# A change to a kernel

A Trainium2 kernel in raw Bass. Each change is traced through the code before it is run; then its result is given, and at the end why.

## The inputs

From the reference program:

~~~python
kernel_name = 'mk_gnn_ffn_d2_gnn_r16_5592f5'
~~~

The reference program's inputs, by name, type and shape:

~~~text
x: float32 [3125, 256]
src: int32 [103125]
dst: int32 [103125]
L0_gnn_W: float32 [4, 64, 256]
L0_gnn_att: float32 [4, 128]
L0_ffn_sW1: float32 [256, 256]
L0_ffn_sb1: float32 [256]
L0_ffn_sW2: float32 [256, 128]
L0_ffn_sb2: float32 [128]
L0_ffn_sW3: float32 [128, 256]
L0_ffn_sb3: float32 [256]
L0_ffn_eW1: float32 [4, 256, 128]
L0_ffn_eb1: float32 [4, 128]
L0_ffn_eW2: float32 [4, 128, 64]
L0_ffn_eb2: float32 [4, 64]
L0_ffn_eW3: float32 [4, 64, 256]
L0_ffn_eb3: float32 [4, 256]
L0_ffn_gW: float32 [256, 4]
L0_ffn_gb: float32 [4]
L1_gnn_W1: float32 [256, 256]
L1_gnn_b1: float32 [256]
L1_gnn_W2: float32 [256, 256]
L1_gnn_b2: float32 [256]
L1_gnn_a: float32 [1]
L1_ffn_attention_mask: float32 [8, 1, 1, 256]
L1_ffn_wr: float32 [256, 1]
L1_ffn_br: float32 [1]
L1_ffn_w1: float32 [256, 1024]
L1_ffn_b1: float32 [1024]
L1_ffn_w2: float32 [1024, 256]
L1_ffn_b2: float32 [256]
~~~

## The kernel

This version passes the check below. Parts that the changes do not touch are left out, as marked.

~~~python
import concourse.bass as bass
from concourse import mybir
from contextlib import ExitStack, contextmanager
FP32 = mybir.dt.float32
BF16 = mybir.dt.bfloat16
FP32R = mybir.dt.float32r
I32 = mybir.dt.int32
ALU = mybir.AluOpType
ACT = mybir.ActivationFunctionType
AXX = mybir.AxisListType.X
N = 3125
P = 125
T = N // P
U = 5
F = 256
KF = F // 128
HEADS = 4
DH = F // HEADS
E = 103125
ROW = E // P
# ... lines 21 to 23 left out
WIN = 256
# ... lines 25 to 30 left out
QB = U * P
# ... lines 32 to 35 left out
D1 = DH + 1
W3 = 3 * D1
# ... lines 38 to 40 left out
MASK_SCALE = 2.0 ** 80
SPLIT = ((0, 112), (112, P))
# ... lines 43 to 48 left out
        def sb(name, shape, dt):
            return ctx.enter_context(nc.sbuf_tensor(name, shape, dt))
        def pb(name, shape, dt):
            return ctx.enter_context(nc.psum_tensor(name, shape, dt))
        def sem(name):
            sems.append(ctx.enter_context(nc.semaphore(name)))
            return sems[-1]
# ... lines 56 to 59 left out
                def _(sp):
                    for s in sems:
                        sp.sem_clear(s)
def batch_stats(v, X, st, mv, MV, i):
    for u in range(U):
        v.bn_stats(out=st[:, u, :], in_=X[:, bass.ds(i * U + u, 1), :].rearrange("p a f -> p (a f)"))
    v.drain()
    for u in range(U):
        v.bn_aggr(out=mv[:, u, :], in_=st[:, u, :])
    v.drain()
    v.tensor_copy(MV[:, bass.ds(i * U, U), :], mv[:, :, :])
    v.drain()
# ... lines 72 to 74 left out
def normalize_batch(v, X, H, MV, rstd, i, hready, t_ready, dve, first):
    for u in range(U):
# ... lines 77 to 79 left out
        v.tensor_scalar(H[:, u, :], X[:, bass.ds(t, 1), :].rearrange("p a f -> p (a f)"),
                        MV[:, bass.ds(t, 1), 0:1].rearrange("p a b -> p (a b)"),
                        rstd[:, bass.ds(t, 1)], ALU.subtract, ALU.mult).then_inc(hready, 1)
# ... lines 83 to 88 left out
            def _(pool):
                g = nc.gpsimd
                g.memset(k.ident[:, :], 0.0)
                g.memset(k.ones[:, :], 1.0)
                g.iota(iota_int[:, :], pattern=[[1, P]], base=0, channel_multiplier=0)
                g.drain()
                g.affine_select(out=k.ident[:, :], in_=k.ident[:, :], compare_op=ALU.not_equal, fill=1.0,
                                base=0, pattern=[[-1, 128]], channel_multiplier=1)
                g.tensor_copy(k.iota_row[:, :], iota_int[:, :])
                g.drain()
                g.tensor_copy(k.ident_bf[:, :], k.ident[:, :])
                g.drain()
def copy_transposed(act, a, ps_t, HT, t_ready, product_ready, ht_ready):
    def batch(i, first):
        for b, tiles in enumerate(BANKS):
# ... lines 104 to 107 left out
            a.activation(HT[:, :, tiles[0] * P:(tiles[0] + n) * P].rearrange("p q (u c) -> p u q c", c=P),
                         ps_t[:, b, 0:n * KF * P].rearrange("p (u q c) -> p u q c", u=n, c=P), ACT.Copy).then_inc(ht_ready, 1)
# ... lines 110 to 112 left out
def transpose_batch(pe, t_, k, H, ps_t, h_ready, ht_ready, t_ready, i, first):
    for b, tiles in enumerate(BANKS):
        if not first:
            pe.wait_ge(ht_ready, 3 * (i - 1) + b + 1)
        pe.wait_ge(h_ready, U * i + tiles[-1] + 1)
# ... lines 118 to 122 left out
def edges_and_projection_phase(k):
    nc = k.nc
    v, a, t_, g = nc.vector, nc.scalar, nc.tensor, nc.gpsimd
    NB = 2 * U
    with scope(nc) as (sb, pb, sem):
        X = k.arena[0:P, 2 * NB * ROW:2 * NB * ROW + 2 * T * F].bitcast(FP32).rearrange("p (t f) -> p t f", t=T)
        H = sb("h_batch", [P, U, F], FP32)
        HT = sb("hT_batch", [128, KF, QB], FP32)
        w_rows = sb("w_rows", [128, KF, F], FP32)
        wT = sb("wT", [128, KF, F], FP32)
        att_b = sb("att_b", [P, 2, HEADS, DH], FP32)
        st = sb("bn_st", [P, U, 6], FP32)
        mv = sb("bn_mv", [P, U, 2], FP32)
        MV = sb("bn_all", [P, T, 2], FP32)
        std = sb("std", [P, T], FP32)
        rstd = sb("rstd", [P, T], FP32)
        eps = sb("eps", [P, 1], FP32)
# ... lines 140 to 145 stand in the diff
        diag8 = sb("es_diag8", [2 * HEADS, 2 * HEADS], FP32)
        limits = sb("es_limits", [P, 2, HEADS], FP32)
        wide = sb("es_wide", [P, HEADS], FP32)
        wide1 = sb("es_wide1", [P, 1], FP32)
        ps_t = pb("ps_t", [128, 3, 512], FP32)
# ... lines 151 to 158 left out
        es_done, esT_psum, esT_done, es_stored = sem("es_done"), sem("esT_psum"), sem("esT_done"), sem("es_stored")
# ... lines 160 to 180 left out
        rows = k.arena[0:P, 0:2 * NB * ROW].bitcast(I32).rearrange("p (n c) -> p n c", n=NB)
# ... lines 182 to 195 left out
        lo = sb("lo", [P, U, WIN], FP32)
# ... lines 197 to 204 left out
        with nc.Block() as block:
            @block.sync
            def _(sp):
                for lo_, hi_ in SPLIT:
                    sp.dma_start(dst_i[lo_:hi_, :], k.dst.rearrange("(p c) -> p c", p=P)[lo_:hi_]).then_inc(loaded, 16)
                    sp.dma_start(src_i[lo_:hi_, :], k.src.rearrange("(p c) -> p c", p=P)[lo_:hi_]).then_inc(loaded, 16)
                for lo_, hi_ in ((0, 112), (112, P - 1)):
                    sp.dma_start(nxt_i[lo_:hi_, :], k.dst[1:1 + (P - 1) * ROW].rearrange("(p c) -> p c", c=ROW)[lo_:hi_]).then_inc(loaded, 16)
                sp.dma_start(nxt_i[P - 1:P, 0:ROW - 1], k.dst[E - ROW + 1:E].rearrange("(p c) -> p c", p=1)).then_inc(loaded, 16)
                sp.dma_start(nxt_i[P - 1:P, ROW - 1:ROW], k.dst[E - 1:E].rearrange("(p c) -> p c", p=1)).then_inc(loaded, 16)
                for lo_, hi_ in SPLIT:
                    sp.dma_start(X[lo_:hi_, :, :], k.x.rearrange("(t p) f -> p t f", p=P)[lo_:hi_]).then_inc(x_loaded, 16)
                sp.dma_start(w_rows[:, :, :],
                             k.L0_gnn_W.rearrange("h o i -> (h o) i").rearrange("(q r) i -> r q i", r=128)).then_inc(w_loaded, 16)
                for j in range(2):
                    sp.dma_start(att_b[:, j, :, :],
                                 k.L0_gnn_att[:, j * DH:(j + 1) * DH].unsqueeze(0).to_broadcast([P, HEADS, DH])).then_inc(att_loaded, 16)
# ... lines 222 to 224 left out
                for lo_, hi_ in SPLIT:
                    sp.dma_start(flat[0:E].rearrange("(p c) -> p c", p=P)[lo_:hi_], key[lo_:hi_, :]).then_inc(key_stored, 16)
                sp.dma_start(flat[E:SROWS * SEG].rearrange("(p c) -> p c", p=1), pad[:, :]).then_inc(key_stored, 16)
                with sp.Fori(0, U) as i:
                    sp.wait_ge(zs_ready, i + 1)
                    for u in range(U):
                        for lo_, hi_ in SPLIT:
                            sp.dma_start(k.z_dram[:, bass.ds(i * U + u, 1), lo_:hi_, :].rearrange("h a p c -> p (a h) c"),
# ... lines 233 to 240 stand in the diff
            def _(pool):
                g.iota(thr_i[:, 0:U], pattern=[[G * P, U]], base=0, channel_multiplier=G)
                g.iota(thr_i[:, U:NB], pattern=[[G * P, U]], base=G, channel_multiplier=G)
                g.iota(low_i[:, :], pattern=[[P, U]], base=0, channel_multiplier=1)
# ... lines 245 to 252 left out
                for j in range(NB):
                    g.indirect_dma_start(out=rows[:, j, :], out_offset=None, in_=k.dst.rearrange("(p c) -> p c", p=P),
                                         in_offset=bass.IndirectOffsetOnAxis(ap=row_i[:, j:j + 1], axis=0)).then_inc(rows_in, 16)
                pool.wait_ge(seg_ready, 1)
                pool.wait_ge(key_stored, 48)
                for j in range(U):
                    for s in range(NSEG):
                        g.indirect_dma_start(out=win[:, j, s * SEG:(s + 1) * SEG], out_offset=None, in_=k.key_dram,
                                             in_offset=bass.IndirectOffsetOnAxis(ap=seg_i[:, j, s:s + 1], axis=0)).then_inc(win_in, 16)
            @block.vector
            def _(dve):
# ... lines 264 to 271 left out
                v.nop().then_inc(key_ready, 1)
# ... lines 273 to 287 left out
                dve.sem_inc(z_free, 3)
                dve.wait_ge(x_loaded, 32)
                layernorm_stats(nc, dve, v, X, st, mv, MV)
                v.nop().then_inc(stats_done, 1)
# ... lines 292 to 323 left out
                def logits(i):
# ... lines 325 to 332 left out
                    v.nop().then_inc(zs_ready, 1)
                    for u in range(U):
                        for j in range(2):
                            v.tensor_tensor(out=prod[:, u, j, :, :], in0=z[:, u, :, 0:DH], in1=att_b[:, j, :, :], op=ALU.mult)
                    v.drain()
                    v.tensor_reduce(out=ered[:, :, :, :].rearrange("p u j h -> p (u j h)"),
                                    in_=prod[:, :, :, :, :].rearrange("p u j h o -> p (u j h) o"), axis=AXX, op=ALU.add)
                    v.drain()
                    v.tensor_copy(k.es[:, bass.ds(i * U, U), :], ered[:, :, 0, :])
                    v.tensor_copy(k.ed[:, bass.ds(i * U, U), :], ered[:, :, 1, :])
                    v.drain()
                normalize_batch(v, X, H, MV, rstd, 0, h_ready, t_ready, dve, True)
                with dve.Fori(1, U) as i:
# ... lines 346 to 352 stand in the diff
                v.tensor_scalar(ends[:, 1, :], ends[:, 1, :], -1.0, None, ALU.mult)
                v.drain().then_inc(ends_done, 1)
                dve.wait_ge(ends_psum, 1)
                v.tensor_reduce(out=ends8[:, :], in_=ps_w[0:2 * HEADS, 0, 0:P], axis=AXX, op=ALU.max)
                v.drain()
                v.tensor_scalar(diag8[:, :], k.ident[0:2 * HEADS, 0:2 * HEADS], ends8[:, 0:1], None, ALU.mult)
# ... lines 359 to 373 left out
                v.nop().then_inc(cut_ready, 1)
# ... lines 375 to 377 left out
            def _(act):
                act.sem_inc(zs_free, 32 * U)
                act.wait_ge(wt_psum, 1)
                a.activation(wT[:, :, :], ps_w[:, :, :], ACT.Copy)
                a.drain().then_inc(wt_ready, 1)
                act.wait_ge(stats_done, 1)
                a.activation(std[:, :], MV[:, :, 1], ACT.Sqrt, bias=eps[:, 0:1])
                a.drain().then_inc(std_done, 1)
                copy_transposed(act, a, ps_t, HT, t_ready, z_ready, ht_ready)
                act.wait_ge(esT_psum, 1)
                a.activation(esT[:, :, :].rearrange("r j p -> r (j p)"), ps_t[0:HEADS * T, 0, 0:2 * P], ACT.Copy)
                a.drain().then_inc(esT_done, 1)
            @block.tensor
            def _(pe):
# ... lines 392 to 404 left out
                def products(i):
                    for b, tiles in enumerate(BANKS):
                        pe.wait_ge(ht_ready, 3 * i + b + 1)
                        pe.wait_ge(z_free, 3 * i + b + 1)
                        for s, u in enumerate(tiles):
# ... lines 410 to 413 left out
                transpose_batch(pe, t_, k, H, ps_t, h_ready, ht_ready, t_ready, 0, True)
                with pe.Fori(1, U) as i:
                    transpose_batch(pe, t_, k, H, ps_t, h_ready, ht_ready, t_ready, i, False)
                    products(i - 1)
# ... lines 418 to 424 stand in the diff
                pe.wait_ge(diag_done, 1)
                t_.matmul(ps_w[0:P, 0, 0:2 * HEADS], k.ones[0:2 * HEADS, 0:P], diag8[:, :], start=True, stop=True)
                t_.drain().then_inc(limits_psum, 1)
                pe.wait_ge(cut_ready, 1)
                pe.wait_ge(esT_done, 1)
                transpose_cuts(t_, k, rq, lo, ps_q, ps_l)
                t_.drain().then_inc(cut_psum, 1)
def cut_keys(nc, v, low, win, rel, rq_i, rq, lo):
    for j in range(U):
        v.scalar_tensor_tensor(out=rel[:, j, :], in0=low[:, j:j + 1].to_broadcast([P, WIN]), scalar=-float(G * N),
# ... lines 435 to 451 left out
    for cut, ps in ((k.rowG, ps_q), (k.colG, ps_l)):
# ... lines 453 to 463 left out
NTB = (T + TQ - 1) // TQ
def zparts(k):
    return k.arena[:, :].rearrange("p (t h e c d) -> p t h e c d", t=T, h=HEADS, e=2, c=3)
def count_phase(k):
    nc = k.nc
    v, a, t_ = nc.vector, nc.scalar, nc.tensor
    with scope(nc) as (sb, pb, sem):
# ... lines 471 to 483 left out
        ps = pb("ps_hist", [128, 3, 2, 512], FP32)
# ... lines 485 to 489 left out
        with nc.Block() as block:
# ... lines 491 to 520 left out
            def _(pool):
                g = nc.gpsimd
                pool.wait_ge(exps_done, 1)
                with pool.Fori(0, T) as t:
# ... lines 525 to 527 left out
                    part = [zparts(k)[:, bass.ds(t, 1), :, :, c, :].rearrange("p a h e c -> p (a h) e c") for c in range(3)]
# ... lines 529 to 625 left out
def more_windows_phase(k, r):
    nc = k.nc
    v, t_, g = nc.vector, nc.tensor, nc.gpsimd
    with scope(nc) as (sb, pb, sem):
# ... lines 630 to 639 left out
        lo = sb("w_lo", [P, U, WIN], FP32)
# ... lines 641 to 645 left out
            def _(pool):
                g.iota(low_i[:, :], pattern=[[P, U]], base=0, channel_multiplier=1)
                g.iota(off_i[:, :, :], pattern=[[0, U], [1, NSEG]], base=0, channel_multiplier=0)
                g.drain()
                g.tensor_copy(low[:, :], low_i[:, :])
                g.tensor_copy(off[:, :, :], off_i[:, :, :])
                g.drain().then_inc(consts, 1)
                pool.wait_ge(seg_ready, 1)
                for j in range(U):
                    for s in range(NSEG):
                        g.indirect_dma_start(out=win[:, j, s * SEG:(s + 1) * SEG], out_offset=None, in_=k.key_dram,
                                             in_offset=bass.IndirectOffsetOnAxis(ap=seg_i[:, j, s:s + 1], axis=0)).then_inc(k.more_in, 16)
            @block.vector
            def _(dve):
                dve.wait_ge(consts, 1)
                v.tensor_scalar(k.base[:, :], k.base[:, :], float(NSEG), None, ALU.add)
                v.drain()
                v.tensor_tensor(out=seg_f[:, :, :], in0=off[:, :, :], in1=k.base[:, :].unsqueeze(2).to_broadcast([P, U, NSEG]), op=ALU.add)
                v.drain()
                v.tensor_scalar(seg_i[:, :, :], seg_f[:, :, :], float(SROWS - 1), None, ALU.min)
                v.drain().then_inc(seg_ready, 1)
                dve.wait_ge(k.more_in, 16 * U * NSEG * r)
                cut_keys(nc, v, low, win, rel, rq_i, rq, lo)
                v.nop().then_inc(cut_ready, 1)
                dve.wait_ge(cut_psum, 1)
                copy_cuts(v, k, ps_q, ps_l)
            @block.tensor
            def _(pe):
                pe.wait_ge(cut_ready, 1)
                transpose_cuts(t_, k, rq, lo, ps_q, ps_l)
                t_.drain().then_inc(cut_psum, 1)
# ... lines 677 to 683 left out
            def _(dve):
                nc.vector.memset(zero[:, :], 0.0)
                nc.vector.drain().then_inc(zero_set, 1)
            @block.sync
            def _(sp):
                sp.wait_ge(zero_set, 1)
                with sp.Fori(0, T) as t:
                    sp.dma_start(k.counts_low[bass.ds(t * P, P), :], zero[:, :]).then_inc(cleared, 16)
                sp.wait_ge(cleared, 16 * T)
def more_counts_phase(k):
    nc = k.nc
    v, t_ = nc.vector, nc.tensor
    with scope(nc) as (sb, pb, sem):
# ... lines 697 to 702 left out
        ps = pb("m_ps", [128, 2, 512], FP32)
# ... lines 704 to 708 left out
            def _(sp):
                sp.sem_inc(stored, 32)
                with sp.Fori(0, T) as i:
                    sp.wait_ge(stored, 32 * (i + 1))
                    sp.dma_start(high[:, :, :], tile(k.counts, i)).then_inc(in_done, 16)
                    sp.dma_start(low[:, :, :], tile(k.counts_low, i)).then_inc(in_done, 16)
                    sp.wait_ge(sum_done, i + 1)
                    sp.dma_start(tile(k.counts, i), high[:, :, :]).then_inc(stored, 16)
                    sp.dma_start(tile(k.counts_low, i), low[:, :, :]).then_inc(stored, 16)
                sp.wait_ge(stored, 32 * (T + 1))
# ... lines 719 to 745 left out
            def _(pe):
                with pe.Fori(0, T) as i:
                    for u in range(U):
                        pe.wait_ge(hot_done, U * i + u + 1)
                        for b, groups in enumerate(HB):
                            for s, gg in enumerate(groups):
                                for c in range(2):
                                    last = t_.matmul(ps[0:P, b, s * P:(s + 1) * P], col_hot[:, gg, :, c], row_hot[:, gg, :, c],
                                                     start=(c == 0), stop=(c == 1))
                        last.then_inc(hist_done, 1)
def transpose_counts_phase(k, name, counts, countsT, with_max):
    nc = k.nc
    v, t_ = nc.vector, nc.tensor
    with scope(nc) as (sb, pb, sem):
# ... lines 760 to 764 left out
        ps = pb(name + "ps", [128, NTB, 512], FP32)
# ... lines 766 to 770 left out
            def _(sp):
                sp.sem_inc(stored, 16)
                if with_max:
                    for h in range(HEADS):
                        sp.dma_start(es_row[:, h, :].rearrange("q (t p) -> q t p", p=P),
                                     k.es_dram[:, h, :].unsqueeze(0).to_broadcast([P, T, P])).then_inc(es_loaded, 16)
                with sp.Fori(0, T) as i:
                    sp.wait_ge(stored, 16 * (i + 1))
                    sp.dma_start(tile[:, :, :], counts.rearrange("(t p) d -> p t d", p=P)[:, :, bass.ds(i * P, P)]).then_inc(tile_in, 16)
                    sp.wait_ge(tr_done, i + 1)
                    sp.dma_start(countsT[bass.ds(i * P, P), :], tr[:, :]).then_inc(stored, 16)
                sp.wait_ge(stored, 16 * (T + 1))
            @block.tensor
            def _(pe):
                with pe.Fori(0, T) as i:
                    pe.wait_ge(tile_in, 16 * (i + 1))
                    for t in range(T):
                        last = t_.matmul(ps[0:P, t // TQ, (t % TQ) * P:(t % TQ + 1) * P], tile[:, t, :], k.ident_bf[0:P, 0:P],
                                         start=True, stop=True)
                    last.then_inc(tr_psum, 1)
# ... lines 791 to 814 left out
def gat_attend_phase(k, name, planes):
    nc = k.nc
    v, a, t_ = nc.vector, nc.scalar, nc.tensor
    TT = T * len(planes)
    RC, R1, R2 = 2, 3, 2
    NC = (N + 511) // 512
    NR = (T + 6) // 7
    with scope(nc) as (sb, pb, sem):
        ec = sb(name + "edge_max", [P, T, HEADS], FP32)
        has = sb(name + "has_edge", [P, T, HEADS], FP32)
        rows = sb(name + "row_terms", [P, 2, HEADS, T], FP32)
# ... lines 826 to 828 left out
        cnt = k.arena[0:P, 10 * N:(10 + RC) * N].rearrange("p (r n) -> p r n", r=RC)
# ... lines 830 to 832 left out
        sums = k.arena[0:D1, 8 * N:10 * N].bitcast(FP32)
        ps = pb(name + "ps_sums", [128, NC, 512], FP32)
        ps_t = pb(name + "ps_back", [128, 512], FP32)
# ... lines 836 to 839 left out
        exp_done, e2_free, w_done, pv_done = sem(name + "exp_done"), sem(name + "e2_free"), sem(name + "w_done"), sem(name + "pv_done")
        head_out, back_psum, back_out = sem(name + "head_out"), sem(name + "back_psum"), sem(name + "back_out")
        act_passed = sem(name + "act_passed")
        uses = [sum(1 for x in range(TT) if x % RC == s) for s in range(RC)]
        with nc.Block() as block:
# ... lines 845 to 896 left out
            def _(act):
# ... lines 898 to 912 left out
                def head(h, first):
# ... lines 914 to 919 left out
                    act.sem_inc(act_passed, 1)
                    for t in range(TT):
                        if t == 2 and not first:
                            head_sums(h - 1)
                        act.wait_ge(pv_done, TT * h + t + 1 - last_use(t, R1, TT) + TT)
                        act.sem_inc(act_passed, 1)
                        a.activation(e1[:, t % R1, :], row_b[:, bass.ds(h % 2, 1), 0, :].rearrange("p a n -> p (a n)"), ACT.Exp,
                                     bias=es_now[:, 0, t % T:t % T + 1]).then_inc(exp_done, 1)
                        act.wait_ge(e2_free, TT * h + t + 1 - last_use(t, R2, TT) + TT)
                        act.sem_inc(act_passed, 1)
                        a.activation(e2[:, t % R2, :], row_b[:, bass.ds(h % 2, 1), 1, :].rearrange("p a n -> p (a n)"), ACT.Exp,
                                     bias=es_now[:, 1, t % T:t % T + 1]).then_inc(exp_done, 1)
# ... lines 932 to 936 left out
            def _(pe):
# ... lines 938 to 949 left out
                def head(h, first):
                    for t in range(TT):
# ... lines 952 to 960 left out
                        last.then_inc(pv_done, 1)
# ... lines 962 to 968 left out
def gat_finish_phase(k):
    nc = k.nc
    v = nc.vector
    with scope(nc) as (sb, pb, sem):
        den = sb("den", [P, HEADS, T], FP32)
        st = sb("fin_bn_st", [P, U, 6], FP32)
        mv = sb("fin_bn_mv", [P, U, 2], FP32)
        x_in = sem("x_in_again")
        with nc.Block() as block:
            @block.sync
            def _(sp):
                sp.dma_start(k.X[:, :, :], k.x.rearrange("(t p) f -> p t f", p=P)).then_inc(x_in, 16)
            @block.vector
            def _(dve):
                v.tensor_scalar(den[:, :, :], k.acc[:, :, :, DH], 1e-16, None, ALU.max)
                v.drain()
                v.reciprocal(den[:, :, :], den[:, :, :])
                v.drain()
                for h in range(HEADS):
                    v.tensor_tensor(out=k.acc[:, h, :, 0:DH], in0=k.acc[:, h, :, 0:DH],
                                    in1=den[:, h, :].unsqueeze(2).to_broadcast([P, T, DH]), op=ALU.mult)
                v.drain()
                dve.wait_ge(x_in, 16)
                for h in range(HEADS):
                    v.tensor_tensor(out=k.X[:, :, h * DH:(h + 1) * DH], in0=k.X[:, :, h * DH:(h + 1) * DH],
# ... lines 994 to 1179 stand in the diff
    return ap.rearrange("(p a) -> p a", a=1)
def moe_phase(k):
    nc = k.nc
    v, a, t_ = nc.vector, nc.scalar, nc.tensor
    X = k.X
# ... lines 1185 to 1188 left out
    with scope(nc) as (sb, pb, sem):
        H = sb("h_moe", [P, U, F], FP32)
        HT = sb("hT_moe", [128, KF, QB], FP32)
        st = sb("bn_st_m", [P, U, 6], FP32)
        mv = sb("bn_mv_m", [P, U, 2], FP32)
        MV = k.MV
# ... lines 1195 to 1221 left out
        ps_t = pb("ps_tm", [128, 3, 512], FP32)
# ... lines 1223 to 1229 left out
        with nc.Block() as block:
# ... lines 1231 to 1340 left out
            def _(act):
# ... lines 1342 to 1345 left out
                def copies(i):
                    for b, tiles in enumerate(BANKS):
                        act.wait_ge(t_ready, 3 * i + b + 1)
                        n = len(tiles)
                        a.activation(HT[:, :, tiles[0] * P:(tiles[0] + n) * P].rearrange("p q (u c) -> p u q c", c=P),
                                     ps_t[:, b, 0:n * KF * P].rearrange("p (u q c) -> p u q c", u=n, c=P), ACT.Copy).then_inc(ht_ready, 1)
# ... lines 1352 to 1450 left out
def convolutions_phase(k, name, counts, countsT):
    nc = k.nc
    v, a, t_ = nc.vector, nc.scalar, nc.tensor
    X = k.X
    NS = U * len(counts)
    TB = NS * U
    NB = 4 * U
    RB, RF = 3, 5
    STEPS = [counts, countsT, counts, countsT]
    CUT = 112
    with scope(nc) as (sb, pb, sem):
        pa = sb(name + "parts_a", [P, T, X2], FP32R)
        pb_ = sb(name + "parts_b", [P, T, X2], FP32R)
        ROWS = [pa, pb_, pa, pb_]
# ... lines 1465 to 1473 left out
        num = sb(name + "num", [P, U], FP32)
# ... lines 1475 to 1477 left out
        bias = sb(name + "bias", [P, 2, F], FP32)
        slope = sb(name + "slope", [P, 1], FP32)
        st = sb(name + "bn_st", [P, U, 6], FP32)
        mv = sb(name + "bn_mv", [P, U, 2], FP32)
        ps = pb(name + "ps", [128, U, 512], FP32)
# ... lines 1483 to 1491 left out
        with nc.Block() as block:
# ... lines 1493 to 1508 left out
            def _(pool):
                for j in range(2):
                    pool.dma_start(W[:, j, :, :], k.args[f"L1_gnn_W{j + 1}"].rearrange("(q i) o -> i q o", i=128)).then_inc(w_in, 16)
                    pool.dma_start(bias[:, j, :], k.args[f"L1_gnn_b{j + 1}"].unsqueeze(0).to_broadcast([P, F])).then_inc(b_in, 16)
                pool.dma_start(slope[:, :], k.args["L1_gnn_a"].unsqueeze(0).to_broadcast([P, 1])).then_inc(b_in, 16)
# ... lines 1514 to 1561 left out
            def _(dve):
# ... lines 1563 to 1612 left out
                def rows_out(n, i):
                    rows = bass.ds(i * U, U)
# ... lines 1615 to 1647 left out
            def _(act):
# ... lines 1649 to 1653 left out
                def hi(n, i):
# ... lines 1655 to 1684 left out
def ffn_phase(k):
    nc = k.nc
    v, a, t_ = nc.vector, nc.scalar, nc.tensor
    X, wr = k.X, k.args
# ... lines 1689 to 1691 left out
    with scope(nc) as (sb, pb, sem):
        H = sb("f_h", [P, U, F], FP32)
        HT = sb("f_hT", [128, KF, QB], FP32)
        MV = k.MV
# ... lines 1696 to 1705 left out
        R = sb("f_rows", [P, T, F], FP32)
# ... lines 1707 to 1712 left out
        before = sb("f_before", [P, P], FP32)
# ... lines 1714 to 1717 left out
        ps_t = pb("f_ps_t", [128, 3, 512], FP32)
# ... lines 1719 to 1726 left out
        with nc.Block() as block:
# ... lines 1728 to 1745 left out
            def _(pool):
                nc.gpsimd.affine_select(out=before[:, :], in_=k.ones[0:P, 0:P], compare_op=ALU.is_gt, fill=0.0, base=0,
                                        pattern=[[-1, P]], channel_multiplier=1)
                nc.gpsimd.drain().then_inc(tri_done, 1)
            @block.vector
            def _(dve):
# ... lines 1752 to 1804 left out
                with dve.Fori(0, U) as i:
                    rows = bass.ds(i * U, U)
# ... lines 1807 to 1815 left out
            def _(act):
# ... lines 1817 to 1820 left out
                def copies(i):
                    for b, tiles in enumerate(BANKS):
                        act.wait_ge(t_ready, 3 * i + b + 1)
                        n = len(tiles)
                        a.activation(HT[:, :, tiles[0] * P:(tiles[0] + n) * P].rearrange("p q (u c) -> p u q c", c=P),
                                     ps_t[:, b, 0:n * KF * P].rearrange("p (u q c) -> p u q c", u=n, c=P), ACT.Copy).then_inc(ht_ready, 1)
                def hidden(i):
                    m = 0
                    for o in range(HB8):
                        for lo, n in HALVES:
                            act.wait_ge(f_done, I1 * i + m + 1)
                            a.activation(A[:, o, lo:lo + n], ps_f[:, m % 2, 0:n], ACT.Gelu_apprx_tanh, bias=b1[:, o:o + 1]).then_inc(f_out, 1)
# ... lines 1833 to 1853 left out
            def _(pe):
# ... lines 1855 to 1882 left out
                t_.transpose(ps_t[0:T, 0, 0:P], wt[:, :], k.ident[0:P, 0:P]).then_inc(wt_psum, 1)
# ... lines 1884 to 1890 left out
def enter_branch(nc):
    for engine in (nc.sync, nc.gpsimd, nc.vector, nc.scalar, nc.tensor):
        engine.nop()
def program(nc, **args):
    k = Env()
    k.nc = nc
    (k.x, k.src, k.dst, k.L0_gnn_W, k.L0_gnn_att) = (args[n] for n in ("x", "src", "dst", "L0_gnn_W", "L0_gnn_att"))
    k.args = args
    k.out = args["out"]
    def dram(name, shape, dt):
# ... lines 1901 to 1907 stand in the diff
    k.counts = dram("counts", [N, N], BF16)
    k.countsT = dram("countsT", [N, N], BF16)
    k.counts_low = dram("counts_low", [N, N], BF16)
    k.countsT_low = dram("countsT_low", [N, N], BF16)
    with scope(nc) as (sb, pb, sem):
        k.rows_in, k.win_in, k.more_in = sem("rows_in"), sem("win_in"), sem("more_in")
        k.ident = sb("ident", [128, 128], FP32)
# ... lines 1915 to 1918 left out
        k.ed = sb("ed", [P, T, HEADS], FP32)
# ... lines 1920 to 1924 left out
        k.MV = sb("row_stats", [P, T, 2], FP32)
        k.top = sb("es_top", [P, HEADS], FP32)
        k.es_mask = sb("es_mask", [P, T, HEADS], FP32)
        k.dst_exp = sb("dst_exp", [P, T, HEADS, 2], FP32)
        k.x_mem = sb("X", [128, T, F], FP32)
        k.X = k.x_mem[0:P]
# ... lines 1931 to 1981 left out
~~~

## The check

Each version is built for the chip and then run in the instruction-level simulator with its race detector on. The run must end, and the outputs must be finite and agree with the reference within bounds. A version can fail by a data race, a semaphore race, a deadlock, NaN or inf, wrong values, a read of memory that it has not written, or a refusal by the build. The simulator fills memory that was never written with NaN and refuses most reads of bytes that still belong to an earlier tile.

## Change 1, to the kernel above

~~~diff
--- before.py
+++ after.py
@@ -140,6 +140,7 @@
         z = sb("z_batch", [P, U, HEADS, DH + 1], FP32)
         prod = sb("prod", [P, U, 2, HEADS, DH], FP32)
         ered = sb("ered", [P, U, 2, HEADS], FP32)
+        ed_h = sb("ed_by_head", [P, HEADS, T], FP32)
         esT = sb("esT", [HEADS * T, 2, P], FP32)
         ends = sb("es_ends", [P, 2, HEADS], FP32)
         ends8 = sb("es_ends8", [2 * HEADS, 1], FP32)
@@ -233,8 +234,8 @@
                                          z[lo_:hi_, u, :, :]).then_inc(zs_free, 16)
                 sp.wait_ge(zs_free, 32 * (T + U))
                 sp.wait_ge(esT_done, 1)
-                for j, rows in enumerate((k.es_dram, k.ed_dram)):
-                    sp.dma_start(rows.rearrange("t h p -> (t h) p"), esT[:, j, :]).then_inc(es_stored, 16)
+                sp.dma_start(k.es_dram.rearrange("t h p -> (t h) p"), esT[:, 0, :]).then_inc(es_stored, 16)
+                sp.dma_start(k.ed_dram.rearrange("h t p -> (h t) p"), esT[:, 1, :]).then_inc(es_stored, 16)
                 sp.wait_ge(es_stored, 32)
                 sp.wait_ge(key_stored, 48)
             @block.gpsimd
@@ -346,7 +347,8 @@
                     normalize_batch(v, X, H, MV, rstd, i, h_ready, t_ready, dve, False)
                     logits(i - 1)
                 logits(U - 1)
-                v.nop().then_inc(es_done, 1)
+                v.tensor_copy(ed_h[:, :, :].rearrange("p h t -> p t h"), k.ed[:, :, :])
+                v.drain().then_inc(es_done, 1)
                 v.tensor_reduce(out=ends[:, 0, :], in_=k.es[:, :, :].rearrange("p t h -> p h t"), axis=AXX, op=ALU.max)
                 v.tensor_reduce(out=ends[:, 1, :], in_=k.es[:, :, :].rearrange("p t h -> p h t"), axis=AXX, op=ALU.min)
                 v.drain()
@@ -418,7 +420,7 @@
                 products(U - 1)
                 pe.wait_ge(es_done, 1)
                 t_.transpose(ps_t[0:HEADS * T, 0, 0:P], k.es[:, :, :].rearrange("p t h -> p (t h)"), k.ident[0:P, 0:P])
-                t_.transpose(ps_t[0:HEADS * T, 0, P:2 * P], k.ed[:, :, :].rearrange("p t h -> p (t h)"), k.ident[0:P, 0:P]).then_inc(esT_psum, 1)
+                t_.transpose(ps_t[0:HEADS * T, 0, P:2 * P], ed_h[:, :, :].rearrange("p h t -> p (h t)"), k.ident[0:P, 0:P]).then_inc(esT_psum, 1)
                 pe.wait_ge(ends_done, 1)
                 t_.transpose(ps_w[0:2 * HEADS, 0, 0:P], ends[:, :, :].rearrange("p j h -> p (j h)"), k.ident[0:P, 0:P])
                 t_.drain().then_inc(ends_psum, 1)
@@ -994,186 +996,194 @@
                                     in1=k.acc[:, h, :, 0:DH], op=ALU.add)
                 v.drain()
                 layernorm_stats(nc, dve, v, k.X, st, mv, k.MV)
+GROUPS = ((0, 4), (4, 4), (8, 4), (12, 4), (16, 4), (20, 5))
+RING = 3
 def gat_separable_phase(k):
     nc = k.nc
-    v, a, t_, g = nc.vector, nc.scalar, nc.tensor, nc.gpsimd
-    R = 2 * U
-    CHUNKS = ((0, 1), (2, 3, 4))
+    v, a, t_ = nc.vector, nc.scalar, nc.tensor
+    NM = len(GROUPS)
+    SLOTS = U
     BANK = ((0, 1, 2, 3, 4), (5, 6, 7, 3, 4))
+    ORDER = (3, 4, 0, 1, 2)
     SHARED, OWN = (3, 4), (0, 1, 2)
-    LAST = {3: 2 * U - 1, 4: 2 * U, 0: U * U - 2, 1: U * U - 1, 2: U * U}
+    SETS = U * HEADS
     with scope(nc) as (sb, pb, sem):
         cnt = sb("cnt_block", [P, T, QB], BF16)
-        ed_b = sb("ed_rows", [P, 2, HEADS, QB], FP32)
-        kinds = sb("kinds", [P, R, 2, QB], BF16)
-        sums = sb("set_sums", [P, U, 2, 3, D1], FP32)
-        tot = sb("set_tot", [P, U, 2, D1], FP32)
-        dst_now = sb("dst_now", [P, U, 2], FP32)
+        ed_b = sb("ed_rows", [P, HEADS, QB], FP32)
+        kinds = sb("kinds", [P, RING * SLOTS, 2, QB], BF16)
+        slope = sb("set_slope", [P, U, W3], FP32)
+        both = sb("set_both", [P, U, W3], FP32)
         num = sb("set_num", [P, U, D1], FP32)
+        den = sb("set_den", [P, U, 1], FP32)
         st = sb("set_bn_st", [P, U, 6], FP32)
         mv = sb("set_bn_mv", [P, U, 2], FP32)
-        x_now = sb("set_x", [P, U, DH], FP32)
-        den = sb("set_den", [P, U, 1], FP32)
         ps = pb("ps_sets", [128, 8, 512], FP32)
         x_in = sem("x_in_again")
-        cnt_in = [sem(f"cnt_in{i}") for i in range(U)]
-        ed_in = sem("ed_in")
-        mask_done, kinds_done, pv_done = sem("mask_done"), sem("kinds_done"), sem("pv_done")
-        shared_copied, own_copied = sem("set_shared_copied"), sem("set_own_copied")
-        combined, act_passed = sem("set_combined"), sem("act_passed")
-        num_done, den_done, x_done = sem("num_done"), sem("den_done"), sem("x_done")
-        SETS = U * HEADS
-        def slot(h, i, s):
-            return U * ((h + i) % 2) + s
+        cnt_in = [sem(f"cnt_in{m}") for m in range(NM)]
+        ed_in = [sem(f"ed_in{h}") for h in range(HEADS)]
+        mask_done, kinds_done, group_done = sem("mask_done"), sem("kinds_done"), sem("group_done")
+        bank_done, slope_done, bank_free = sem("bank_done"), sem("slope_done"), sem("bank_free")
+        act_passed = sem("act_passed")
+        def slots(m):
+            first = SLOTS * (m % RING)
+            return first, first + GROUPS[m][1]
         with nc.Block() as block:
             @block.sync
             def _(sp):
-                sp.sem_inc(pv_done, U * R)
-                sp.sem_inc(shared_copied, len(SHARED))
-                sp.sem_inc(own_copied, 2 * len(OWN))
-                sp.sem_inc(combined, 1)
-                sp.sem_inc(kinds_done, T)
-                sp.sem_inc(ed_in, 32)
-                def load(j):
-                    sp.wait_ge(ed_in, 32 * HEADS * j + 32)
-                    for h in range(HEADS):
-                        for lo_, hi_ in SPLIT:
-                            sp.dma_start(ed_b[lo_:hi_, bass.ds(j % 2, 1), h, :].rearrange("q a (t p) -> q (a t) p", p=P),
-                                         k.ed_dram[bass.ds(j * U, U), h, :].unsqueeze(0).to_broadcast([hi_ - lo_, U, P])).then_inc(ed_in, 16)
-                    for i in range(U):
-                        sp.wait_ge(kinds_done, HEADS * T * j + (i + 1) * U)
-                        for lo_, hi_ in SPLIT:
-                            sp.dma_start(cnt[lo_:hi_, i * U:(i + 1) * U, :],
-                                         k.counts.rearrange("(t p) d -> p t d", p=P)[lo_:hi_, i * U:(i + 1) * U, bass.ds(j * QB, QB)]).then_inc(cnt_in[i], 16)
-                load(0)
+                sp.sem_inc(group_done, NM - 1)
+                sp.sem_inc(bank_free, 2 * U)
+                def load_ed(j, h):
+                    for lo_, hi_ in SPLIT:
+                        sp.dma_start(ed_b[lo_:hi_, h, :],
+                                     k.ed_dram[h, bass.ds(j * U, U), :].rearrange("(a t) p -> a (t p)", a=1).to_broadcast([hi_ - lo_, QB]))\
+                            .then_inc(ed_in[h], 16)
+                def load_cnt(j, m):
+                    t0, n = GROUPS[m]
+                    for lo_, hi_ in SPLIT:
+                        sp.dma_start(cnt[lo_:hi_, t0:t0 + n, :],
+                                     k.counts.rearrange("(t p) d -> p t d", p=P)[lo_:hi_, t0:t0 + n, bass.ds(j * QB, QB)]).then_inc(cnt_in[m], 16)
+                load_ed(0, 0)
+                for m in range(NM):
+                    load_cnt(0, m)
+                    if 0 < m < HEADS:
+                        load_ed(0, m)
                 for lo_, hi_ in SPLIT:
                     sp.dma_start(k.X[lo_:hi_, :, :], k.x.rearrange("(t p) f -> p t f", p=P)[lo_:hi_]).then_inc(x_in, 16)
                 with sp.Fori(1, U) as j:
-                    load(j)
+                    for h in range(HEADS - 1):
+                        sp.wait_ge(mask_done, T * (HEADS * (j - 1) + h + 1))
+                        load_ed(j, h)
+                    for m in range(NM):
+                        if m == NM - 2:
+                            sp.wait_ge(mask_done, T * HEADS * j)
+                            load_ed(j, HEADS - 1)
+                        sp.wait_ge(kinds_done, T * (HEADS * j - 1) + sum(GROUPS[m]))
+                        load_cnt(j, m)
             @block.scalar
             def _(act):
-                def masks(j, h, i):
+                def scaled(j, h, some):
                     q = HEADS * j + h
-                    for chunk in CHUNKS:
-                        whole = i in (1, 2)
-                        act.wait_ge(pv_done, U * (T * q + U * i + (U if whole else chunk[-1] + 1)))
+                    for u in some:
+                        pos = ORDER.index(u)
+                        act.wait_ge(bank_free, U * q + U + pos + 1)
                         act.sem_inc(act_passed, 1)
-                        for s in chunk:
-                            a.activation(kinds[:, slot(h, i, s), 0, :], ed_b[:, bass.ds(j % 2, 1), h, :].rearrange("p a d -> p (a d)"),
-                                         ACT.Relu, scale=MASK_SCALE, bias=k.es_mask[:, U * i + s, h:h + 1]).then_inc(mask_done, 1)
-                def copies(q, half):
-                    act.wait_ge(combined, q + 1)
-                    for u in SHARED:
-                        act.wait_ge(pv_done, U * T * q + U * U * (U - 1) + LAST[u] + U * R)
-                        a.activation(sums[:, u, :, :, :].rearrange("p e c d -> p (e c d)"), ps[0:P, BANK[half][u], 0:2 * W3],
-                                     ACT.Copy).then_inc(shared_copied, 1)
+                        act.wait_ge(bank_done, U * q + pos + 1)
+                        act.sem_inc(act_passed, 1)
+                        a.activation(slope[:, u, :], ps[0:P, BANK[h % 2][u], W3:2 * W3], ACT.Copy,
+                                     scale=k.dst_exp[:, bass.ds(U * j + u, 1), h, 1:2].rearrange("p a e -> p (a e)")).then_inc(slope_done, 1)
+                def masks(j, h, m, part, first):
+                    t0, n = GROUPS[m]
+                    if m == 0 and part[0] == 0:
+                        act.wait_ge(ed_in[h], 32 * (j + 1))
+                        act.sem_inc(act_passed, 1)
+                    if part[0] == 0 and m == RING - 1:
+                        if not (first and h == 0):
+                            act.wait_ge(bank_done, U * (HEADS * j + h))
+                            act.sem_inc(act_passed, 1)
+                    elif part[0] == 0:
+                        act.wait_ge(group_done, (NM - 1) * (HEADS * j + h) + (m + RING + 1 if m < RING else m - RING + NM))
+                        act.sem_inc(act_passed, 1)
+                    for s in range(*part):
+                        a.activation(kinds[:, slots(m)[0] + s, 0, :], ed_b[:, h, :], ACT.Relu, scale=MASK_SCALE,
+                                     bias=k.es_mask[:, t0 + s, h:h + 1]).then_inc(mask_done, 1)
                 def block_masks(j, first):
-                    act.wait_ge(ed_in, 32 * HEADS * (j + 1) + 32)
-                    act.sem_inc(act_passed, 1)
                     for h in range(HEADS):
-                        for i in range(U):
-                            masks(j, h, i)
-                            if i == 0 and not (first and h == 0):
-                                copies(HEADS * j + h - 1, (h - 1) % 2)
+                        before = None if first and h == 0 else (j, h - 1) if h else (j - 1, HEADS - 1)
+                        for m in range(NM):
+                            n = GROUPS[m][1]
+                            if m == 1 and before:
+                                masks(j, h, m, (0, 2), first)
+                                scaled(*before, SHARED)
+                                masks(j, h, m, (2, n), first)
+                                scaled(*before, OWN)
+                            else:
+                                masks(j, h, m, (0, n), first)
                 block_masks(0, True)
                 with act.Fori(1, U) as j:
                     block_masks(j, False)
-                copies(SETS - 1, 1)
+                scaled(U - 1, HEADS - 1, ORDER)
             @block.vector
             def _(dve):
+                def make_kinds(j, h, m):
+                    q = HEADS * j + h
+                    t0, n = GROUPS[m]
+                    lo, hi = slots(m)
+                    if h == 0:
+                        dve.wait_ge(cnt_in[m], 32 * (j + 1))
+                    dve.wait_ge(mask_done, T * q + t0 + n)
+                    v.tensor_tensor(out=kinds[:, lo:hi, 0, :], in0=kinds[:, lo:hi, 0, :], in1=cnt[:, t0:t0 + n, :], op=ALU.min)
+                    v.drain()
+                    v.tensor_tensor(out=kinds[:, lo:hi, 1, :], in0=cnt[:, t0:t0 + n, :], in1=kinds[:, lo:hi, 0, :],
+                                    op=ALU.subtract).then_inc(kinds_done, n)
+                def add_full(j, h, some):
+                    q = HEADS * j + h
+                    for u in some:
+                        dve.wait_ge(slope_done, U * q + ORDER.index(u) + 1)
+                        v.scalar_tensor_tensor(out=both[:, u, :], in0=ps[0:P, BANK[h % 2][u], 0:W3],
+                                               scalar=k.dst_exp[:, bass.ds(U * j + u, 1), h, 0:1].rearrange("p a e -> p (a e)"),
+                                               in1=slope[:, u, :], op0=ALU.mult, op1=ALU.add).then_inc(bank_free, 1)
+                def add_parts():
+                    v.tensor_reduce(out=num[:, :, :], in_=both[:, :, :].rearrange("p u (c d) -> p u d c", c=3), axis=AXX, op=ALU.add)
+                    v.drain()
+                    v.tensor_scalar(den[:, :, :], num[:, :, DH:D1], 1e-16, None, ALU.max)
+                    v.drain()
+                    v.reciprocal(den[:, :, :], den[:, :, :])
+                    v.drain()
+                def add_to_x(j, h):
+                    for u in range(U):
+                        x = k.X[:, bass.ds(U * j + u, 1), h * DH:(h + 1) * DH].rearrange("p a d -> p (a d)")
+                        v.scalar_tensor_tensor(out=x, in0=num[:, u, 0:DH], scalar=den[:, u, :], in1=x, op0=ALU.mult, op1=ALU.add)
+                    v.drain()
                 def block_kinds(j, first):
                     for h in range(HEADS):
-                        q = HEADS * j + h
-                        for i in range(U):
-                            if h == 0:
-                                dve.wait_ge(cnt_in[i], 32 * (j + 1))
-                            if i == 3 and not (first and h == 0):
-                                reciprocals(q - 1)
-                            if i == 4 and h == 1 and not first:
-                                stats(j - 1)
-                            if i == 1 and not (first and h == 0):
-                                copies(q - 1, (h - 1) % 2)
-                            for chunk in CHUNKS:
-                                dve.wait_ge(mask_done, T * q + U * i + chunk[-1] + 1)
-                                lo, n = slot(h, i, chunk[0]), len(chunk)
-                                tiles = cnt[:, U * i + chunk[0]:U * i + chunk[0] + n, :]
-                                v.tensor_tensor(out=kinds[:, lo:lo + n, 0, :], in0=kinds[:, lo:lo + n, 0, :], in1=tiles, op=ALU.min)
-                                v.drain()
-                                v.tensor_tensor(out=kinds[:, lo:lo + n, 1, :], in0=tiles, in1=kinds[:, lo:lo + n, 0, :],
-                                                op=ALU.subtract).then_inc(kinds_done, n)
-                def copies(q, half):
-                    dve.wait_ge(combined, q + 1)
-                    for u in OWN:
-                        dve.wait_ge(pv_done, U * T * q + U * U * (U - 1) + LAST[u] + U * R)
-                        v.tensor_copy(sums[:, u, :, :, :].rearrange("p e c d -> p (e c d)"), ps[0:P, BANK[half][u], 0:2 * W3])\
-                            .then_inc(own_copied, 1)
-                def reciprocals(q):
-                    dve.wait_ge(num_done, q + 1)
-                    v.tensor_scalar(den[:, :, :], num[:, :, DH:D1], 1e-16, None, ALU.max)
-                    v.drain()
-                    v.reciprocal(den[:, :, :], den[:, :, :])
-                    v.drain().then_inc(den_done, 1)
-                def stats(j):
-                    dve.wait_ge(x_done, HEADS * (j + 1))
-                    batch_stats(v, k.X, st, mv, k.MV, j)
+                        before = None if first and h == 0 else (j, h - 1) if h else (j - 1, HEADS - 1)
+                        for m in range(NM):
+                            if before:
+                                if m == 1:
+                                    add_full(*before, SHARED)
+                                if m == 2:
+                                    add_full(*before, OWN)
+                                if m == 3:
+                                    v.drain()
+                                    add_parts()
+                                if m == 4:
+                                    add_to_x(*before)
+                            if m == 5 and h == 0 and not first:
+                                batch_stats(v, k.X, st, mv, k.MV, j - 1)
+                            make_kinds(j, h, m)
+                dve.wait_ge(x_in, 32)
                 block_kinds(0, True)
                 with dve.Fori(1, U) as j:
                     block_kinds(j, False)
-                copies(SETS - 1, 1)
-                reciprocals(SETS - 1)
-                stats(U - 1)
+                add_full(U - 1, HEADS - 1, ORDER)
+                v.drain()
+                add_parts()
+                add_to_x(U - 1, HEADS - 1)
+                batch_stats(v, k.X, st, mv, k.MV, U - 1)
             @block.tensor
             def _(pe):
                 parts = zparts(k)
                 with pe.Fori(0, U) as j:
                     for h in range(HEADS):
                         q = HEADS * j + h
-                        for i in range(U):
-                            banks = [(0, 1, 2), (3, 4)] if i == 0 else [(3, 4), (0, 1, 2)] if i == U - 1 else [range(U)]
-                            for turn, some in enumerate(banks):
-                                for s in range(U):
-                                    t = U * i + s
-                                    for chunk in CHUNKS:
-                                        if turn == 0 and s == chunk[0]:
-                                            pe.wait_ge(kinds_done, T * q + U * i + chunk[-1] + 1 + T)
+                        for m, (t0, n) in enumerate(GROUPS):
+                            pe.wait_ge(kinds_done, T * q + t0 + n)
+                            turns = [OWN, SHARED] if m == 0 else [SHARED, OWN] if m == NM - 1 else [range(U)]
+                            for some in turns:
+                                for s in range(n):
+                                    t = t0 + s
                                     for u in some:
-                                        bank = ps[0:P, BANK[h % 2][u]]
                                         if t == 0:
-                                            if u in SHARED:
-                                                pe.wait_ge(shared_copied, len(SHARED) * q + SHARED.index(u) + 1)
-                                            else:
-                                                pe.wait_ge(own_copied, len(OWN) * q + u + 1)
+                                            pe.wait_ge(bank_free, U * q + ORDER.index(u) + 1 + (U if u in SHARED else 0))
                                         for e in range(2):
-                                            last = t_.matmul(bank[:, e * W3:(e + 1) * W3], kinds[:, slot(h, i, s), e, u * P:(u + 1) * P],
+                                            last = t_.matmul(ps[0:P, BANK[h % 2][u], e * W3:(e + 1) * W3],
+                                                             kinds[:, slots(m)[0] + s, e, u * P:(u + 1) * P],
                                                              parts[:, t, h, e, :, :].rearrange("p c d -> p (c d)"),
                                                              start=(t == 0 and e == 0), stop=(t == T - 1 and e == 1))
-                                        last.then_inc(pv_done, 1)
-            @block.gpsimd
-            def _(pool):
-                pool.wait_ge(x_in, 32)
-                with pool.Fori(0, U) as j:
-                    with pool.Fori(0, HEADS) as h:
-                        pool.wait_ge(shared_copied, len(SHARED) * (HEADS * j + h + 2))
-                        pool.wait_ge(own_copied, len(OWN) * (HEADS * j + h + 3))
-                        g.tensor_tensor(out=tot[:, :, :, :], in0=sums[:, :, :, 1, :], in1=sums[:, :, :, 2, :], op=ALU.add)
-                        g.tensor_copy(dst_now[:, :, :], k.dst_exp[:, bass.ds(U * j, U), bass.ds(h, 1), :].rearrange("p t h e -> p t (h e)"))
-                        g.drain()
-                        g.tensor_tensor(out=tot[:, :, :, :], in0=tot[:, :, :, :], in1=sums[:, :, :, 0, :], op=ALU.add)
-                        g.drain().then_inc(combined, 1)
-                        g.tensor_tensor(out=tot[:, :, :, :], in0=tot[:, :, :, :],
-                                        in1=dst_now[:, :, :].unsqueeze(3).to_broadcast([P, U, 2, D1]), op=ALU.mult)
-                        g.drain()
-                        g.tensor_tensor(out=num[:, :, :], in0=tot[:, :, 0, :], in1=tot[:, :, 1, :], op=ALU.add)
-                        g.drain().then_inc(num_done, 1)
-                        pool.wait_ge(den_done, HEADS * j + h + 1)
-                        g.tensor_tensor(out=num[:, :, 0:DH], in0=num[:, :, 0:DH], in1=den[:, :, :].to_broadcast([P, U, DH]), op=ALU.mult)
-                        g.drain()
-                        g.tensor_copy(x_now[:, :, :], k.X[:, bass.ds(U * j, U), bass.ds(h * DH, DH)])
-                        g.drain()
-                        g.tensor_tensor(out=num[:, :, 0:DH], in0=num[:, :, 0:DH], in1=x_now[:, :, :], op=ALU.add)
-                        g.drain()
-                        g.tensor_copy(k.X[:, bass.ds(U * j, U), bass.ds(h * DH, DH)], num[:, :, 0:DH])
-                        g.drain().then_inc(x_done, 1)
+                                        if t == T - 1:
+                                            last.then_inc(bank_done, 1)
+                            if m < NM - 1:
+                                last.then_inc(group_done, 1)
 HALF = (QB + 1) // 2
 HALVES = [(0, HALF), (HALF, QB - HALF)]
 def column(ap):
@@ -1901,7 +1911,7 @@
         return nc.dram_tensor(name, shape, dt, kind="Internal").ap()
     k.z_dram = dram("z_dram", [HEADS, T, P, DH + 1], FP32)
     k.es_dram = dram("es_dram", [T, HEADS, P], FP32)
-    k.ed_dram = dram("ed_dram", [T, HEADS, P], FP32)
+    k.ed_dram = dram("ed_dram", [HEADS, T, P], FP32)
     k.key_dram = dram("key_dram", [SROWS, SEG], FP32)
     k.rows_dram = dram("rows_dram", [2, HEADS, T, P], FP32)
     k.wt_dram = dram("wt_dram", [T, P], FP32)
~~~

### Trace

1. The hunks, in order.
 - Edge phase: adds SBUF `ed_h` [P,HEADS,T].
 - SP store: `ed_dram` becomes [HEADS,T,P] and is stored as `(h t) p`.
 - DVE: copies `k.ed` into `ed_h`, and `es_done` moves from a nop to a drain.
 - PE: the second transpose reads `ed_h`.
 - Separable phase: six groups, a ring of three slot groups, and new `ed_b`, `kinds`, `slope`, `both`. New semaphores are `cnt_in[m]`, `ed_in[h]`, `group_done`, `bank_done`, `slope_done`, `bank_free`. The gpsimd block goes, and DVE and ACT combine the sums.
 - `program`: the `ed_dram` shape.

2. Is `ed_h` complete before PE reads it? `logits(U - 1)` ends in a drain after writing `k.ed`. Then come `v.tensor_copy(ed_h...)` and `v.drain().then_inc(es_done, 1)`, and PE waits for `es_done`. Source and destination are both viewed as [p,t,h]. The transpose output is [100,125] in columns 125 to 249, and row h*25+t goes to `ed_dram[h,t]`. The store waits for `esT_done`, and the allocation has the same order. Other readers of `ed_dram` in left-out lines cannot be seen.

3. `load_ed`: `k.ed_dram[h, ds(j*U,U), :]` is [5,125], rearranged to [1,625] and broadcast to 112 or 13 partitions. The destination `ed_b[lo_:hi_, h, :]` has 625 columns in order (t p), which is the column order of `cnt`. Each load adds 2*16 to `ed_in[h]`. ACT waits for 32(j+1) at m=0, so j=0 needs 32 and j=4 needs 160. Heads 0 to 3 are loaded at start by `load_ed(0,0)` and by m=1,2,3. The shapes and counts agree.

4. Can an `ed_b` or `cnt` reload overtake a reader? For j=1, h=0 SP waits for `mask_done` >= 25, which is all masks of q=0. For h=3 it waits for 100. For `cnt` group m=0 it waits for `kinds_done` >= 25*3+4=79, which is group 0 of q=3. For m=5 it waits for 75+25=100. The increment sits on the subtract, the last reader of `cnt`, and the min before it is drained. Both reuses are ordered.

5. Ring slots. Groups 0..5 start at slots 0,5,10,0,5,10, and the 5-tile group fills 10..14 of 15. `group_done` starts at 5.
 - q=0: m=0 waits 4, m=1 waits 5, m=2 waits for nothing and its slots are fresh. m=3 waits 6 (PE finished group 0), m=4 waits 7, m=5 waits 8 (group 2).
 - q=1: m=0 waits 9, which is 5+4, so group 3 of q=0 is finished. m=1 waits 10 (group 4). m=2 waits `bank_done` >= 5, which is the last group of q=0.
 - q=19: m=0 waits 99=5+90+4, which is group 3 of q=18.
 PE reads only after `kinds_done`, so the wait also covers the DVE reads and writes of those slots.

6. Does the split of m=1 into (0,2) and (2,4) lose a wait or a count? The slot wait is made at part[0]==0 and covers the whole group. Masks add 2 and 2, giving T*q+8 at the end, which DVE requires. For the last group the count is 25(q+1). Nothing is lost.

7. Banks. `bank_free` starts at 10 and DVE adds one per u in order 3,4,0,1,2.
 - PE at q=0: u=0 waits 3, u=1 waits 4, u=2 waits 5, u=3 waits 6, u=4 waits 7. The initial 10 meets all of them.
 - q=1: own banks 5,6,7 wait 8..10. Bank 3 waits 11, which is the first `add_full` of q=0, and bank 4 waits 12.
 - q=2: u=0 waits 13, the third `add_full` of q=0, which freed bank 0.
 - q=19: u=3 waits 101=10+90+1, which is q=18.
 ACT reads bank u, then `slope_done` lets DVE read the same bank, then `bank_free` lets PE in. ACT may be on bank 4 while DVE is on bank 3, which are different banks. The Trainium skill's PSUM page makes two engines in one bank and quadrant a collision, and this chain keeps them apart.

8. `bank_done` order: in group 5 the turns are SHARED then OWN, so t=24 completes u=3,4,0,1,2, matching `ORDER`. The TensorE page says matmuls complete in program order. `start` is set only at t=0, e=0. The e=1 columns 195..389 then find their bits cleared and overwrite, and 390 columns fit the bank.

9. Can the initial `sp.sem_inc` mix with other increments? PE's first `group_done` needs `kinds_done`, which needs masks, which need ACT's wait for 4 from SP. DVE's first `bank_free` needs `slope_done`, which ACT gives after waiting for 6, available only from SP's 10. Both are ordered.

10. Is there a deadlock around m=0 and m=1? At q=1 PE runs OWN on group 0, then waits 11 for bank 3. DVE adds SHARED after `make_kinds` of group 0 and needs `slope_done` 1. ACT gives it after two masks of group 1, needing `group_done` 10 and `bank_done` 1, both from q=0. ACT then needs `bank_done` 5 for OWN, also q=0 work. DVE's OWN addition comes before group 2 and needs only those. ACT m=3 needs group 0 of q=1, which is now free to run. SP's wait for 100 masks before `load_cnt(j,4)` rests only on block j-1. No cycle forms.

11. Buffers. `slope[u]` is rewritten after `bank_free` >= 5q+5+pos+1; for q=1, pos=0 that is 11, the `add_full` of q=0. `both` is written at m=1,2, drained at m=3, reduced, and drained before the next head. `num` and `den` have drains on each dependency, and `add_to_x` ends with a drain. DVE waits for `x_in` 32 first. `batch_stats(j-1)` at m=5, h=0 follows `add_to_x(j-1,3)` at m=4. The tail after the loop covers q=19 and batch 4.

12. Arithmetic: `both` = full*dst_exp0 + slope sums*dst_exp1, then a sum over c=3 with `p u (c d) -> p u d c`, divided by column 64 and added to x. The old block computed the same sum in another order. Parity h%2 equals q%2, since there are four heads.

13. Operands and space. `add_full` has one PSUM input, with `slope` in SBUF and a [P,1] scalar. ACT's `scale` is a [P,1] fp32 at a loop-dependent offset; the skill's ScalarE page allows per-partition pointer operands for scale and does not speak of a dynamic one. Space: `kinds` +12500, `ed_b` -10000, removed gpsimd buffers -11720, `slope` and `both` +7800, net -1420 bytes. The edge phase grows by 400 bytes, and its total cannot be formed.

14. Weighing: no count or order breaks. The riskiest new access is PE's t=0 write to shared banks 3 and 4, closed by `bank_free` with the extra U. What remains open is a builder limit on the dynamic scale operand and unseen readers of `ed_dram`. The forecast is a pass.

Verdict before the run: it passes the check (chance of passing: 85 in 100).

### Result

The version passed the check.

## Why change 1 passed

A near version failed with a semaphore race:

~~~text
SemaphoreRace: PE (I-8331) increments semaphore 197:group_done from 8 to 9 and is not ordered after Activation (I-6382)'s wait for it >= 7, which can be met by PE (I-8234) (incremented it to 7) and also by this update: on hardware the wait may pass after either.
~~~

From that version to this one (the hunks that bear on the fault; one other is left out):

~~~diff
--- before.py
+++ after.py
@@ -1031,5 +1031,5 @@
             @block.sync
             def _(sp):
-                sp.sem_inc(group_done, RING)
+                sp.sem_inc(group_done, NM - 1)
                 sp.sem_inc(bank_free, 2 * U)
                 def load_ed(j, h):
@@ -1072,11 +1072,15 @@
                         a.activation(slope[:, u, :], ps[0:P, BANK[h % 2][u], W3:2 * W3], ACT.Copy,
                                      scale=k.dst_exp[:, bass.ds(U * j + u, 1), h, 1:2].rearrange("p a e -> p (a e)")).then_inc(slope_done, 1)
-                def masks(j, h, m, part):
+                def masks(j, h, m, part, first):
                     t0, n = GROUPS[m]
                     if m == 0 and part[0] == 0:
                         act.wait_ge(ed_in[h], 32 * (j + 1))
                         act.sem_inc(act_passed, 1)
-                    if part[0] == 0:
-                        act.wait_ge(group_done, NM * (HEADS * j + h) + m + 1)
+                    if part[0] == 0 and m == RING - 1:
+                        if not (first and h == 0):
+                            act.wait_ge(bank_done, U * (HEADS * j + h))
+                            act.sem_inc(act_passed, 1)
+                    elif part[0] == 0:
+                        act.wait_ge(group_done, (NM - 1) * (HEADS * j + h) + (m + RING + 1 if m < RING else m - RING + NM))
                         act.sem_inc(act_passed, 1)
                     for s in range(*part):
@@ -1089,10 +1093,10 @@
                             n = GROUPS[m][1]
                             if m == 1 and before:
-                                masks(j, h, m, (0, 2))
+                                masks(j, h, m, (0, 2), first)
                                 scaled(*before, SHARED)
-                                masks(j, h, m, (2, n))
+                                masks(j, h, m, (2, n), first)
                                 scaled(*before, OWN)
                             else:
-                                masks(j, h, m, (0, n))
+                                masks(j, h, m, (0, n), first)
                 block_masks(0, True)
                 with act.Fori(1, U) as j:
@@ -1182,6 +1185,4 @@
                             if m < NM - 1:
                                 last.then_inc(group_done, 1)
-                            else:
-                                t_.nop().then_inc(group_done, 1)
 HALF = (QB + 1) // 2
 HALVES = [(0, HALF), (HALF, QB - HALF)]
~~~

The easiest place to break is the reuse of the three-deep ring of `kinds` slots, above all the handover of group 5.

In the near version `group_done` started at 3 and ACT waited for `NM * (HEADS * j + h) + m + 1`. At q=1, m=0 that is 7, which is 3+4: group 3 of q=0. Group 5's increment came from `t_.nop().then_inc(group_done, 1)`, the sixth, from 8 to 9. This matches the message's values, so I-8331 is that nop and I-8234 is group 3's last matmul.

The rule is on the skill's PSUM page: a nop runs on the sequencer, which waits for dispatch and not completion. Its increment may arrive before the matmuls', so 7 could be reached with group 3 still reading its slots. The message states that same ambiguity.

Here `if m < NM - 1: last.then_inc(group_done, 1)` gives five increments per set, all on matmuls, which complete in program order by the TensorE page. Group 5 is seen through `act.wait_ge(bank_done, U * (HEADS * j + h))`, where `bank_done` also sits on matmuls. The start value 5 and the new formula fit: q=1, m=0 waits for 9=5+4.

The trace in hindsight. Step 5 decided it: the start value meets the waits 4 and 5 on fresh slots, and its recounted waits 6, 7, 8, then 9, 10 and `bank_done` 5, and 99 at q=19, each name the group that last used the slots. Step 8 supplied the completion order of matmuls that these counts need. The trace did not say that group 5's signal sits on a matmul and not on a nop, the one point that the near version broke.

The result settles step 13's doubt on the loop-dependent `scale` pointer and the unformed space total, both for this build. Step 2 left other readers of `ed_dram` in left-out lines open, and the check found no fault there. Behaviour on a chip is not run.

To carry over. When a counted semaphore guards ring slots read by matmuls, check for each increment that signals those reads complete that it sits on a matmul or an explicit drain and not on a bare trailing nop. Then recount start value, increments per set and every wait together.
